# A change to a kernel

A Trainium2 kernel in raw Bass. Each change is traced through the code before it is run; then its result is given, and at the end why.

## The inputs

From the reference program:

~~~python
kernel_name = 'mk_audio_tower_d1_tok_audfeat512_r4_81dd2d'
~~~

The reference program's inputs, by name, type and shape:

~~~text
x: float32 [32, 125, 24]
L0_tok_W: float32 [128, 120]
L0_tok_b: float32 [128]
L0_tok_gamma: float32 [128]
L0_tok_beta: float32 [128]
L0_attn_Wq: float32 [128, 128]
L0_attn_bq: float32 [128]
L0_attn_Wk: float32 [128, 128]
L0_attn_bk: float32 [128]
L0_attn_Wv: float32 [128, 128]
L0_attn_bv: float32 [128]
L0_attn_Wo: float32 [128, 128]
L0_attn_bo: float32 [128]
L0_ffn_gate_w: float32 [16, 128]
L0_ffn_re_w1: float32 [16, 128, 512]
L0_ffn_re_b1: float32 [16, 512]
L0_ffn_re_w2: float32 [16, 512, 128]
L0_ffn_re_b2: float32 [16, 128]
L0_ffn_se_w1: float32 [2, 128, 512]
L0_ffn_se_b1: float32 [2, 512]
L0_ffn_se_w2: float32 [2, 512, 128]
L0_ffn_se_b2: float32 [2, 128]
~~~

## The kernel

This version passes the check below. Parts that the changes do not touch are left out, as marked.

~~~python
from contextlib import ExitStack
import concourse.bass as bass
from concourse import mybir
P = 128
F32 = mybir.dt.float32
ALU = mybir.AluOpType
ACT = mybir.ActivationFunctionType
AX = mybir.AxisListType
# ... lines 9 to 15 stand in the diff
    for name, width in groups:
        out[name] = (at, at + width)
        at += width
# ... lines 19 to 23 left out
def build(nc, xT, tok_w, columns, wide, rows, re_w1, re_w2, se_w1, se_w2, re_b2, se_b2, re_b1, out):
    D, B, T = xT.shape
    CTX = tok_w.shape[0] // D
    S = T - CTX + 1
    C = tok_w.shape[1]
    H, DH = 8, 16
    HP = 2 * DH
    G = H * HP // P
    E, _, F = re_w1.shape
    SH = se_w1.shape[0]
    EX = E + SH
    FB = F // P
# ... lines 36 to 41 stand in the diff
    NT = (K * N + E * (TS - 1)) // TS
    WE = F + FB + FB * C
    U = 8
    PRE = 4
# ... lines 46 to 49 left out
    wide_at, wide_n = spans(WIDE)
    row_at, row_n = spans(ROWS)
    with ExitStack() as ctx:
        def sb(name, shape):
            return ctx.enter_context(nc.sbuf_tensor(name, shape, F32))
        def sem(name):
            return ctx.enter_context(nc.semaphore(name))
        cols_sb = sb("cols_sb", [P, col_n])
        wide_sb = sb("wide_sb", [P, wide_n])
        rows_sb = sb("rows_sb", [1, row_n])
        tokw_sb = sb("tokw_sb", [CTX * D, C])
# ... lines 61 to 67 stand in the diff
        x2_all = store[0:S, :].rearrange("p (b c) -> p b c", b=B)
        y_all = sb("y_all", [S, B, C])
        bn_st = sb("bn_st", [P, NCH, 6])
# ... lines 71 to 105 left out
        x2t = sb("x2t", [P, 2, S])
        BE = B * E
        pick = w_flat[0:S, 0:K * BE].rearrange("s (k b e) -> s k b e", k=K, b=B)
        logits, left, hit = (w_flat[0:S, (K + n) * BE:(K + n + 1) * BE].rearrange("s (b e) -> s b e", b=B)
                             for n in range(3))
        h_flat = hg_t[:, :, :, :].rearrange("p n f t -> p (n f t)")
        chosen = h_flat[0:S, 0:BE].rearrange("s (b e) -> s b e", b=B)
        upto = h_flat[0:S, BE:3 * BE].rearrange("s (n b e) -> s n b e", n=2, b=B)
        top = sb("top", [S, K, B])
        first = sb("first", [S, B])
        zsum = sb("zsum", [S, B])
# ... lines 117 to 124 stand in the diff
        tile_pairs = sb("tile_pairs", [S, E, E])
        tile_at = sb("tile_at", [S, E])
        tile_end = sb("tile_end", [S, E])
        slot_at = sb("slot_at", [S, E])
# ... lines 129 to 141 stand in the diff
        yg = pad_v[:, 0:U * C].rearrange("p (n c) -> p n c", n=U)
        shared = x2_all
        back = w_flat[0:S, 0:8 * K * C].rearrange("s (n b k c) -> s n b k c", n=4, b=2, k=K)
        tokens = nc.dram_tensor("tokens", [N, C], F32, kind="Internal").ap()
        results = nc.dram_tensor("results", [1 + K * N + NT * TS, C], F32, kind="Internal").ap()
        ident = wide_sb[:, wide_at["ident"][0]:wide_at["ident"][1]]
        ident_s = ident[0:S, 0:S]
# ... lines 149 to 151 left out
        gate_w = wide_sb[:, wide_at["gate"][0]:wide_at["gate"][1]]
        head_of = wide_sb[:, wide_at["head_of"][0]:wide_at["head_of"][1]].rearrange("p (g h) -> p g h", g=G)
        rank = wide_sb[0:S, wide_at["rank"][0]:wide_at["rank"][1]]
        before = wide_sb[0:S, wide_at["before"][0]:wide_at["before"][0] + S]
        every = wide_sb[0:S, wide_at["every"][0]:wide_at["every"][0] + S]
# ... lines 157 to 162 stand in the diff
        ones = rows_sb[0:1, row_at["ones"][0]:row_at["ones"][0] + S]
        def column(name, n=0):
            at = col_at[name][0] + n
            return cols_sb[:, at:at + 1]
        ps = ctx.enter_context(nc.psum_tensor("ps", [P, 8, 512], F32))
# ... lines 168 to 171 left out
        w_in = sem("w_in")
        stored = sem("stored")
        pads_zero = sem("pads_zero")
# ... lines 175 to 229 left out
        x2t_sb = sem("x2t_sb")
        x2t_kept = sem("x2t_kept")
        lg_psum = sem("lg_psum")
        lg_sb = sem("lg_sb")
        gstep = sem("gstep")
# ... lines 235 to 240 stand in the diff
        b2_added = sem("b2_added")
        x2_kept = sem("x2_kept")
# ... lines 243 to 249 stand in the diff
        xg_in = [sem(f"xg_in{n}") for n in range(U)]
        w_t_sb = sem("w_t_sb")
        xg_psum = sem("xg_psum")
# ... lines 253 to 258 left out
        back_in = [sem(f"back_in{n}") for n in range(4)]
        part = sem("part")
        routed_added = sem("routed_added")
# ... lines 262 to 266 left out
        def after(eng, s, n, most=B, per=1):
            n = count(n, most)
            if n is not None:
                eng.wait_ge(s, n * per if per != 1 else n)
# ... lines 271 to 280 left out
        def lives(b):
            return not isinstance(b, int) or 0 <= b < B
        def pairs(eng, step, lag, lo):
            for i in range(lo):
                step(i, i % 2)
            with eng.Fori(lo, B - 1, 2) as i:
                for u in range(2):
                    step(i + u, u)
            for i in range(B, B + lag):
                step(i, i % 2)
# ... lines 291 to 299 stand in the diff
            lo = U
            hi = lo + (NT - 2 - lo) // U * U
            for i in range(-2, lo):
# ... lines 303 to 314 left out
        def _(sp):
            for i in range(CTX):
                sp.dma_start(xt_all[i * D:(i + 1) * D, :, :], xT[:, :, i:i + S]).then_inc(frames_in, 16)
            sp.dma_start(wide_sb[:, :], wide).then_inc(params_in, 16)
            sp.dma_start(rows_sb[:, :], rows).then_inc(params_in, 16)
            for e in range(0, E, 4):
                sp.dma_start(w_all[:, e:e + 4, 0:F], re_w1[e:e + 4].rearrange("e h f -> h e f")).then_inc(w_in, 16)
                for c in range(FB):
                    sp.dma_start(w_all[:, e:e + 4, F + FB + c * C:F + FB + (c + 1) * C],
                                 re_w2[e:e + 4, c * P:(c + 1) * P].rearrange("e p h -> p e h")).then_inc(w_in, 16)
            sp.dma_start(w_all[:, :, F:F + FB], re_b1).then_inc(w_in, 16)
# ... lines 326 to 337 stand in the diff
            def fetch(m, r):
                after(sp, routed_added, 2 * m - 6)
                sp.dma_start(back[:, r, :, :, :], items_y[:, bass.ds(2 * m, 2), :, :]).then_inc(back_in[r], 16)
# ... lines 341 to 344 left out
                    fetch(m + u, u)
            with sp.Fori(0, NCH) as c:
                sp.wait_ge(y_done, c + 1)
# ... lines 348 to 354 stand in the diff
            nc.gpsimd.memset(v_pad[:, :, :, :], 0.0).then_inc(pads_zero, 1)
# ... lines 356 to 361 stand in the diff
            pairs(pool, keep_h2, 0, 0)
# ... lines 363 to 370 stand in the diff
            def load(t):
                if t >= U:
                    pool.wait_ge(xg_psum, t - U + 1)
# ... lines 374 to 380 left out
            for t in range(U):
                load(t)
            for t in range(NT):
# ... lines 384 to 389 stand in the diff
            pe.wait_ge(tokw_in, 32)
            def tok_chunk(c, p):
                after(pe, tok_sb, c - 1, NCH)
                nc.tensor.matmul(ps[:, p, 0:CW], tokw_sb[:, :], xt_all[0:CTX * D, bass.ts(c, CB), :],
# ... lines 394 to 408 left out
            def slot(i, r):
# ... lines 410 to 418 left out
                def scores(half):
# ... lines 420 to 425 left out
                    for j in (2 * half, 2 * half + 1):
                        for g in range(G):
                            rows_j = slice(HP * j, HP * j + HP)
                            mm = nc.tensor.matmul(ps[0:S, j, g * S:(g + 1) * S], q_t[rows_j, (r + 1) % 2, g, :],
                                                  k_t[rows_j, (r + 1) % 4, g, :], start=True, stop=True)
                    mm.then_inc(s_psum, 1)
                def turn_prob(half):
# ... lines 433 to 438 left out
                    for n in range(4):
                        mm = nc.tensor.transpose(ps[0:S, 4 + half, n * S:(n + 1) * S],
                                                 prob[:, r % 2, half, n, :], ident_s)
                    mm.then_inc(p_t_psum, 1)
                scores(0)
                if lives(i + 3):
# ... lines 445 to 447 left out
                    nc.tensor.transpose(ps[:, M0, 0:S], xln[:, (r + 3) % 2, :], ident_s).then_inc(x_t_psum, 1)
                scores(1)
                if lives(i - 1):
# ... lines 451 to 454 left out
                    for g in range(G):
                        mm = nc.tensor.transpose(ps[0:S, M1, g * P:(g + 1) * P], o_pad[:, (r + 3) % 2, g, :], ident)
                    mm.then_inc(o_psum, 1)
                if lives(i + 3):
# ... lines 459 to 461 left out
                    for g in range(G):
                        mm = nc.tensor.matmul(ps[:, M0, g * S:(g + 1) * S], wk[:, g, :], xlnt[:, (r + 3) % 2, :],
                                              start=True, stop=True)
                    mm.then_inc(k_psum, 1)
                turn_prob(0)
                turn_prob(1)
                if lives(i - 1):
# ... lines 469 to 471 left out
                    nc.tensor.transpose(ps[:, M0, 0:S], onorm[:, (r + 3) % 2, :, :].rearrange("s h d -> s (h d)"),
                                        ident_s).then_inc(o_t_psum, 1)
                if lives(i + 2):
# ... lines 475 to 477 left out
                    for g in range(G):
                        mm = nc.tensor.matmul(ps[0:S, M1, 256:256 + H], k_t[:, (r + 2) % 4, g, :], head_of[:, g, :],
                                              start=(g == 0), stop=(g == G - 1))
                    mm.then_inc(ks_psum, 1)
                if lives(i):
# ... lines 483 to 485 left out
                    for g in range(G):
                        mm = nc.tensor.matmul(ps[:, 4 + g, 0:4 * S],
                                              v_pad[:, r, 4 * g:4 * g + 4, :].rearrange("s h d -> s (h d)"),
                                              probs[:, g, :, :], start=True, stop=True)
                    mm.then_inc(pv_psum, 1)
                if lives(i + 2):
# ... lines 492 to 494 left out
                    for g in range(G):
                        mm = nc.tensor.transpose(ps[:, M0, g * S:(g + 1) * S],
                                                 qpad[:, r % 2, g * 4:(g + 1) * 4, :].rearrange("s h d -> s (h d)"),
                                                 ident_s)
                    mm.then_inc(q_t_psum, 1)
# ... lines 500 to 509 left out
                    nc.tensor.matmul(ps[0:S, M1, 0:2 * C], xlnt[:, (r + 3) % 2, :], wqv,
                                     start=True, stop=True).then_inc(qv_psum, 1)
            slots(pe, slot)
# ... lines 513 to 519 stand in the diff
                    after(pe, lg_sb, b - 2)
                    nc.tensor.matmul(ps[0:S, 3 - p, 0:E], x2t[:, 1 - p, :], gate_w,
                                     start=True, stop=True).then_inc(lg_psum, 1)
            pairs(pe, gate_step, 1, 4)
            pe.wait_ge(w_in, W_ALL)
            pe.wait_ge(x2t_kept, B)
            pe.wait_ge(lg_sb, B)
            def chunk(c):
                for e in range(SH):
                    for fb in range(FB):
                        after(pe, f1_sb, c * (SH * FB) + (e * FB + fb - FB + 1), 10 ** 6)
                        nc.tensor.matmul(ps[:, fb, 0:CW], w1_sb[:, e, fb * P:(fb + 1) * P],
                                         xt_all[:, bass.ts(c, CB), :], start=True, stop=True).then_inc(f1_psum, 1)
                after(pe, shared_sb, c, 10 ** 6)
                for s in range(CB):
                    for e in range(SH):
                        if s == 0:
                            pe.wait_ge(f1_sb, c * (SH * FB) + (e + 1) * FB)
                        for fb in range(FB):
                            mm = nc.tensor.matmul(ps[0:S, 4, s * C:(s + 1) * C], act_t[:, e, fb, s * S:(s + 1) * S],
                                                  w2_sb[:, e, fb, :], start=(e == 0 and fb == 0),
                                                  stop=(e == SH - 1 and fb == FB - 1))
                mm.then_inc(f2_psum, 1)
            chunk(0)
            chunk(1)
            pe.wait_ge(chosen_ok, 1)
            flat = chosen[:, :, :].rearrange("s b e -> s (b e)")
            nc.tensor.matmul(ps[0:S, 6, 0:B * E], before, flat, start=True, stop=True).then_inc(ranks_psum, 1)
# ... lines 548 to 559 stand in the diff
                    t, q = i + 2, (r + 2) % U
                    pe.wait_ge(xg_in[q], rounds(t, q, 1))
                    after(pe, xg_sb, t - 1, NT)
                    nc.tensor.transpose(ps[:, q % 2, 0:TS], xg[:, q, :], ident).then_inc(xg_psum, 1)
                if has(i + 1):
# ... lines 565 to 568 left out
                    for fb in range(FB):
                        mm = nc.tensor.matmul(ps[:, 2 + q % 2, fb * TS:(fb + 1) * TS], w_t[:, q % 4, fb * P:(fb + 1) * P],
                                              xg_t[:, q % 4, :], start=True, stop=True)
                    mm.then_inc(up_psum, 1)
                if has(i):
                    pe.wait_ge(up_sb, i + 1)
                    after(pe, yg_sb, i - 1, NT)
                    for fb in range(FB):
                        at = F + FB + fb * C
                        mm = nc.tensor.matmul(ps[:, 4 + r % 2, 0:C], hg_t[:, r % 4, fb, :], w_t[:, r % 4, at:at + C],
                                              start=(fb == 0), stop=(fb == FB - 1))
# ... lines 580 to 598 stand in the diff
            act.dma_start(cols_sb[:, :], columns).then_inc(tokw_in, 16)
            act.wait_ge(tokw_in, 32)
            with act.Fori(0, NCH - 1, 2) as c0:
                for u in range(2):
                    c = c0 + u
                    act.wait_ge(tok_psum, c + 1)
                    nc.scalar.activation(hid_t[:, bass.ts(c, CB), :].rearrange("p b s -> p (b s)"), ps[:, u, 0:CW],
                                         ACT.Relu, bias=column("tok_b")).then_inc(tok_sb, 1)
            act.wait_ge(bn_var, 1)
            nc.scalar.activation(bn_t[:, 1:2], bn_t[:, 0:1], ACT.Sqrt).then_inc(bn_std, 1)
            def keep_y(b, p):
                act.wait_ge(y_psum, b + 1)
                nc.scalar.copy(y_all[:, b, :], ps[0:S, 2 + p, 0:C]).then_inc(y_sb, 1)
# ... lines 612 to 616 left out
            nc.scalar.copy(bo_v[:, :], ps[0:1, M1, 0:C]).then_inc(bo_sb, 1)
            def slot(i, r):
                def exp(half):
                    b = i + 1
                    if lives(b):
                        act.wait_ge(s_sub, 2 * b + half + 1)
                        x = prob[:, (r + 1) % 2, half, :, :]
                        nc.scalar.activation(x, x, ACT.Exp).then_inc(s_exp, 1)
# ... lines 625 to 631 left out
                if lives(i + 3):
# ... lines 633 to 635 left out
                    nc.scalar.copy(xlnt[:, (r + 3) % 2, :], ps[:, M0, 0:S]).then_inc(x_t_sb, 1)
                exp(0)
                if lives(i + 3):
# ... lines 639 to 641 left out
                    for g in range(G):
                        nc.scalar.activation(k_t[:, (r + 3) % 4, g, :], ps[:, M0, g * S:(g + 1) * S], ACT.Relu,
                                             bias=column("bk", g)).then_inc(k_sb, 1)
                keep_prob_t(0)
                keep_prob_t(1)
                if lives(i - 1):
# ... lines 648 to 650 left out
                    nc.scalar.copy(o_t[:, (r + 3) % 2, :], ps[:, M0, 0:S]).then_inc(o_t_sb, 1)
                exp(1)
                if lives(i):
# ... lines 654 to 656 left out
                    for j in (0, 1):
                        rows_j = slice(HP * j, HP * j + HP)
                        cp = nc.scalar.copy(o_pad[rows_j, r % 2, :, :], ps[rows_j, 4:6, j * S:(j + 1) * S])
                    cp.then_inc(o_low, 1)
# ... lines 661 to 667 left out
            act.wait_ge(var2, 1)
            nc.scalar.activation(std2[:, :], rstd2[:, :], ACT.Sqrt).then_inc(std2_ok, 1)
# ... lines 670 to 696 stand in the diff
                    act.wait_ge(up_psum, t + 1)
                    after(act, down_psum, t - 3, NT)
                    for fb in range(FB):
                        g = nc.scalar.activation(hg_t[:, q % 4, fb, :], ps[:, 2 + q % 2, fb * TS:(fb + 1) * TS], ACT.Gelu,
# ... lines 701 to 713 stand in the diff
            dve.wait_ge(tokw_in, 32)
            for c in range(NCH):
                dve.wait_ge(tok_sb, c + 1)
                v.bn_stats(bn_st[:, c, :], hid_t[:, c * CB:(c + 1) * CB, :].rearrange("p b s -> p (b s)"))\
                 .then_inc(tok_stats, 1)
            dve.wait_ge(tok_stats, NCH)
            v.bn_aggr(bn_mv[:, :], bn_st[:, :, :]).then_inc(bn_step, 1)
            dve.wait_ge(bn_step, 1)
            v.tensor_scalar(bn_t[:, 0:1], bn_mv[:, 1:2], BN_EPS, None, ALU.add).then_inc(bn_var, 1)
            dve.wait_ge(bn_std, 1)
            v.reciprocal(bn_t[:, 2:3], bn_t[:, 1:2]).then_inc(bn_step, 1)
            dve.wait_ge(bn_step, 2)
            v.tensor_tensor(bn_t[:, 2:3], bn_t[:, 2:3], column("tok_gamma"), ALU.mult).then_inc(bn_step, 1)
            dve.wait_ge(bn_step, 3)
            v.scalar_tensor_tensor(bn_t[:, 3:4], bn_mv[:, 0:1], bn_t[:, 2:3], column("tok_beta"),
                                   ALU.mult, ALU.subtract).then_inc(bn_step, 1)
            dve.wait_ge(bn_step, 4)
            def join_stats(mean, var, done, ready):
                v.tensor_tensor(mean[:, :], st_all[:, :, 1], st_all[:, :, 4], ALU.add).then_inc(ln_step, 1)
                v.tensor_tensor(half_gap[:, :], st_all[:, :, 1], st_all[:, :, 4], ALU.subtract).then_inc(ln_step, 1)
                dve.wait_ge(ln_step, done + 2)
                v.tensor_scalar(mean[:, :], mean[:, :], 0.5, None, ALU.mult).then_inc(ln_step, 1)
                v.scalar_tensor_tensor(half_gap[:, :], half_gap[:, :], 0.25 * C, half_gap[:, :],
                                       ALU.mult, ALU.mult).then_inc(ln_step, 1)
                dve.wait_ge(ln_step, done + 4)
                v.tensor_tensor(var[:, :], st_all[:, :, 2], st_all[:, :, 5], ALU.add).then_inc(ln_sum, 1)
                dve.wait_ge(ln_sum, done // 2 + 1)
                v.tensor_tensor(var[:, :], var[:, :], half_gap[:, :], ALU.add).then_inc(ln_sum, 1)
                dve.wait_ge(ln_sum, done // 2 + 2)
                v.tensor_scalar(var[:, :], var[:, :], 1.0 / C, LN_EPS, ALU.mult, ALU.add).then_inc(ready, 1)
            def y_step(b, p):
                if lives(b):
                    after(dve, y_psum, b - 1)
                    v.tensor_scalar(yt[:, p, :], hid_t[:, b, :], bn_t[:, 2:3], bn_t[:, 3:4],
                                    ALU.mult, ALU.subtract).then_inc(yt_sb, 1)
# ... lines 749 to 755 left out
            pairs(dve, y_step, 2, 4)
            dve.wait_ge(y_stats, B)
            join_stats(mean1, rstd1, 0, var1)
# ... lines 759 to 765 stand in the diff
                    if not lives(b):
                        return
# ... lines 768 to 771 left out
                    v.tensor_reduce(top4, scores, AX.X, ALU.max).then_inc(s_max, 1)
                    dve.wait_ge(s_max, 2 * b + half + 1)
                    v.tensor_tensor(prob[:, (r + 1) % 2, half, :, :].rearrange("s (j g) t -> s j g t", g=G), scores,
                                    top4.unsqueeze(3).broadcast_to([S, 2, G, S]), ALU.subtract).then_inc(s_sub, 1)
                row_max(0)
                if lives(i - 1):
# ... lines 778 to 780 left out
                    v.reciprocal(orec[:, (r + 3) % 2, :], o[:, :, DH]).then_inc(o_rec, 1)
                    dve.wait_ge(o_rec, b + 1)
                    after(dve, o_t_psum, b - 1)
                    v.tensor_tensor(onorm[:, (r + 3) % 2, :, :], o[:, :, 0:DH],
                                    orec[:, (r + 3) % 2, :].unsqueeze(2).broadcast_to([S, H, DH]),
                                    ALU.mult).then_inc(o_sb, 1)
                row_max(1)
                if lives(i + 2):
                    b = i + 2
                    dve.wait_ge(ks_psum, b + 1)
                    v.tensor_scalar(kden[:, r % 2, :], ps[0:S, M1, 256:256 + H], ATT_EPS, None,
                                    ALU.add).then_inc(ks_read, 1)
                    dve.wait_ge(ks_read, b + 1)
                    v.reciprocal(krec[:, r % 2, :], kden[:, r % 2, :]).then_inc(ks_rec, 1)
# ... lines 795 to 797 left out
                    v.scalar_tensor_tensor(qpad[:, r % 2, :, 0:DH], q_sb[:, r % 2, :, :], 0.0,
                                           krec[:, r % 2, :].unsqueeze(2).broadcast_to([S, H, DH]),
                                           ALU.max, ALU.mult).then_inc(q_scaled, 1)
                if lives(i):
# ... lines 802 to 804 left out
                    for j in (2, 3):
                        rows_j = slice(HP * j, HP * j + HP)
                        cp = v.tensor_copy(o_pad[rows_j, r % 2, :, :], ps[rows_j, 4:6, j * S:(j + 1) * S])
                    cp.then_inc(o_high, 1)
                if lives(i - 1):
# ... lines 810 to 812 left out
                    v.tensor_tensor(h2[:, (r + 3) % 2, :], ps[0:S, M1, 0:C], y_all[:, b, :],
                                    ALU.add).then_inc(h2_sb, 1)
# ... lines 815 to 818 left out
                if lives(i + 4):
                    b = i + 4
                    after(dve, x_t_psum, b - 1)
                    v.tensor_scalar(xln[:, r % 2, :], y_all[:, b, :], mean1[:, bass.ds(b, 1)],
                                    rstd1[:, bass.ds(b, 1)], ALU.subtract, ALU.mult).then_inc(x_ln, 1)
                if lives(i + 3):
# ... lines 825 to 827 left out
                    v.tensor_tensor(q_sb[:, (r + 3) % 2, :, :].rearrange("s h d -> s (h d)"), ps[0:S, M1, 0:C], bq,
                                    ALU.add).then_inc(qv_sb, 1)
# ... lines 830 to 837 left out
            v.reciprocal(rstd2[:, :], std2[:, :]).then_inc(rstd2_ok, 1)
            dve.wait_ge(rstd2_ok, 1)
            def gate_step(b, p):
                if lives(b):
                    after(dve, x2t_psum, b - 1)
                    after(dve, x2_kept, b - 1)
                    v.tensor_scalar(x2[:, p, :], y_all[:, b, :], mean2[:, bass.ds(b, 1)], rstd2[:, bass.ds(b, 1)],
                                    ALU.subtract, ALU.mult).then_inc(x2_sb, 1)
                if lives(b - 2):
                    dve.wait_ge(lg_psum, b - 1)
                    v.tensor_copy(logits[:, b - 2, :], ps[0:S, 2 + p, 0:E]).then_inc(lg_sb, 1)
# ... lines 849 to 851 left out
            def then(ins):
                steps[0] += 1
                ins.then_inc(gstep, 1)
                dve.wait_ge(gstep, steps[0])
            wide3 = [S, B, E]
            then(v.tensor_copy(left[:, :, :], logits[:, :, :]))
            for k in range(K):
# ... lines 859 to 863 left out
                then(v.tensor_tensor(pick[:, k, :, :], hit[:, :, :], first[:, :].unsqueeze(2).broadcast_to(wide3),
                                     ALU.is_equal))
                then(v.scalar_tensor_tensor(left[:, :, :], pick[:, k, :, :], -3.0e38, left[:, :, :],
                                            ALU.mult, ALU.add))
# ... lines 868 to 873 stand in the diff
            then(v.tensor_copy(upto[:, 0, :, :], cnt))
            a, d = 0, 1
            while d < B:
                then(v.tensor_tensor(upto[:, 1 - a, d:B, :], upto[:, a, d:B, :], upto[:, a, 0:B - d, :], ALU.add))
# ... lines 878 to 893 left out
            for k in range(K):
                then(v.tensor_tensor(hit[:, :, :], pick[:, k, :, :], upto[:, o, :, :], ALU.mult))
                then(v.tensor_reduce(slot_f[:, k, :], hit[:, :, :], AX.X, ALU.add))
            then(v.tensor_scalar(slot_tile[:, :, :], slot_f[:, :, :], 1.0 / TS, -(TS - 1) / (2.0 * TS),
# ... lines 898 to 916 stand in the diff
            then(v.tensor_scalar(token_of[:, :], token_of[:, :], MAGIC, None, ALU.add))
            then(v.tensor_scalar(token_of[:, :], token_of[:, :], MAGIC, 0.0, ALU.subtract, ALU.max))
            v.tensor_copy(token_u[:, :], token_of[:, :]).then_inc(items_ok, 1)
            v.tensor_copy(item_u[:, :], item_of[:, :]).then_inc(items_ok, 1)
            ended = h_flat[0:1, 0:NT * (E - 1)].rearrange("o (t e) -> o t e", t=NT)
            then(v.tensor_tensor(ended, tile_end[0:1, 0:E - 1].unsqueeze(1).broadcast_to([1, NT, E - 1]),
                                 numbers[0:1, 0:NT].unsqueeze(2).broadcast_to([1, NT, E - 1]), ALU.is_le))
# ... lines 924 to 951 stand in the diff
                    e = dve.value_load(tile_u[0:1, bass.ds(t, 1)], min_val=0, max_val=E - 1)
                    after(dve, down_psum, t - 3, NT)
# ... lines 954 to 956 left out
                    v.tensor_copy(xg_t[:, q % 4, :], ps[:, q % 2, 0:TS]).then_inc(xg_sb, 1)
                if has(i):
                    dve.wait_ge(down_psum, i + 1)
                    if not (isinstance(i, int) and i < U):
# ... lines 961 to 976 stand in the diff
                                                 y_all[:, b, :], ALU.mult, ALU.add)
                    if k < K - 1:
                        ins.then_inc(part, 1)
# ... lines 980 to 991 stand in the diff
                v.tensor_tensor(y_all[:, seqs, :], y_all[:, seqs, :], shared[:, seqs, :], ALU.add).then_inc(y_done, 1)
def kernel(**inputs):
    import numpy as np
# ... lines 995 to 998 left out
    H, DH = 8, 16
    C = a["L0_tok_W"].shape[0]
    E, _, F = a["L0_ffn_re_w1"].shape
    B, T, D = a["x"].shape
# ... lines 1003 to 1007 left out
    S, K = T - a["L0_tok_W"].shape[1] // D + 1, 4
    NT = (K * B * S + E * (P - 1)) // P
# ... lines 1010 to 1015 stand in the diff
    b1 = a["L0_ffn_se_b1"].reshape(-1, P).T
    re_b1 = a["L0_ffn_re_b1"].reshape(E, F // P, P).transpose(2, 0, 1)
    columns = np.concatenate([a["L0_tok_b"][:, None], a["L0_tok_gamma"][:, None], a["L0_tok_beta"][:, None],
                              padded_heads(a["L0_attn_bk"]).reshape(2, P).T, b1, a["L0_attn_bv"][:, None]], axis=1)
    wide = np.concatenate([padded_heads(a["L0_attn_Wk"].T), a["L0_attn_Wq"].T, a["L0_attn_Wv"].T, a["L0_attn_Wo"].T,
                           a["L0_ffn_gate_w"].T, np.eye(P, dtype=f32),
                           head_of.transpose(1, 0, 2).reshape(P, 2 * H),
                           np.broadcast_to(np.arange(E, 0, -1, dtype=f32), (P, E)),
                           np.triu(np.ones((P, P), f32), 1), np.ones((P, P), f32),
# ... lines 1025 to 1031 stand in the diff
              "rows": rows, "re_w1": a["L0_ffn_re_w1"], "re_w2": a["L0_ffn_re_w2"], "se_w1": a["L0_ffn_se_w1"],
              "se_w2": a["L0_ffn_se_w2"], "re_b2": a["L0_ffn_re_b2"], "se_b2": a["L0_ffn_se_b2"], "re_b1": re_b1}
    arrays = {k: np.ascontiguousarray(v) for k, v in arrays.items()}
# ... lines 1035 to 1039 left out
~~~

## The check

Each version is built for the chip and then run in the instruction-level simulator with its race detector on. The run must end, and the outputs must be finite and agree with the reference within bounds. A version can fail by a data race, a semaphore race, a deadlock, NaN or inf, wrong values, a read of memory that it has not written, or a refusal by the build. The simulator fills memory that was never written with NaN and refuses most reads of bytes that still belong to an earlier tile.

## Change 1, to the kernel above

~~~diff
--- before.py
+++ after.py
@@ -9,7 +9,7 @@
 COLUMNS = [("tok_b", 1), ("tok_gamma", 1), ("tok_beta", 1), ("bk", 2), ("b1", 8), ("bv", 1)]
 WIDE = [("wk", 256), ("wqv", 256), ("wo", 128), ("gate", 16), ("ident", 128), ("head_of", 16), ("rank", 16),
         ("before", 128), ("every", 128), ("before_e", 256), ("bq", 128), ("numbers", 136), ("item_no", 128),
-        ("spare_no", 136)]
+        ("spare_no", 136), ("difference", 128)]
 ROWS = [("bo", 128), ("ones", 128)]
 def spans(groups):
     at, out = 0, {}
@@ -36,6 +36,7 @@
     K = 4
     CB = 4
     NCH = B // CB
+    QR = P // CB
     CW = CB * S
     N = B * S
     TS = P
@@ -61,7 +62,6 @@
         w_all = sb("w_all", [P, E, WE])
         w1_sb = sb("w1_sb", [P, SH, F])
         w2_sb = sb("w2_sb", [P, SH, FB, C])
-        b2_sb = sb("b2_sb", [EX, C])
         xt_all = sb("xt_all", [P, B, S])
         store = sb("store", [P, B * C])
         hid_t = store[:, 0:B * S].rearrange("p (b s) -> p b s", b=B)
@@ -117,8 +117,8 @@
         zrec = sb("zrec", [S, B])
         gate_v = sb("gate_v", [S, K, B])
         comb = sb("comb", [S, B, EX])
-        comb_b = sb("comb_b", [S, 2, EX])
-        comb_t = sb("comb_t", [EX, 2, S])
+        comb_b = sb("comb_b", [S, 2, CB, QR])
+        comb_t = sb("comb_t", [P, 2, S])
         act_t = sb("act_t", [P, 2, FB, CW])
         total = sb("total", [S, E])
         tiles_of = sb("tiles_of", [S, E])
@@ -129,13 +129,15 @@
         slot_f = sb("slot_f", [S, K, B])
         slot_tile = sb("slot_tile", [S, K, B])
         slot_row = sb("slot_row", [S, K, B])
+        row_bias = slot_row[:, :, :].rearrange("s k b -> s (k b)")
         tile_e = sb("tile_e", [1, NT])
         tile_u = ctx.enter_context(nc.sbuf_tensor("tile_u", [1, NT], mybir.dt.int32))
         item_of = sb("item_of", [P, NT])
         token_of = sb("token_of", [P, NT])
         item_u = ctx.enter_context(nc.sbuf_tensor("item_u", [P, NT], mybir.dt.uint32))
         token_u = ctx.enter_context(nc.sbuf_tensor("token_u", [P, NT], mybir.dt.uint32))
-        row_hot = h_flat[0:S, 0:4 * TS].rearrange("s (n r) -> s n r", n=4)
+        b2_sb = h_flat[:, 0:CB * C].rearrange("p (n c) -> p n c", n=CB)
+        row_sign = h_flat[0:S, 0:4 * TS].rearrange("s (n r) -> s n r", n=4)
         tile_hot = h_flat[0:S, 4 * TS:4 * TS + 4 * NT].rearrange("s (n t) -> s n t", n=4)
         xg = sb("xg", [P, U, C])
         xg_t = sb("xg_t", [P, 4, TS])
@@ -157,6 +159,7 @@
         before_e = wide_sb[0:S, wide_at["before_e"][0]:wide_at["before_e"][1]].rearrange("p (e f) -> p e f", e=E)
         numbers = wide_sb[:, wide_at["numbers"][0]:wide_at["numbers"][1]]
         item_no = wide_sb[0:S, wide_at["item_no"][0]:wide_at["item_no"][1]]
+        difference = wide_sb[:, wide_at["difference"][0]:wide_at["difference"][1]]
         spare_no = wide_sb[:, wide_at["spare_no"][0]:wide_at["spare_no"][1]]
         bq = wide_sb[0:S, wide_at["bq"][0]:wide_at["bq"][1]]
         bo = rows_sb[0:1, row_at["bo"][0]:row_at["bo"][1]]
@@ -235,6 +238,8 @@
         g_diff = sem("g_diff")
         g_exp = sem("g_exp")
         cb_sb = sem("cb_sb")
+        b2_zero = sem("b2_zero")
+        b2_in = sem("b2_in")
         cbt_psum = sem("cbt_psum")
         cbt_sb = sem("cbt_sb")
         b2_psum = sem("b2_psum")
@@ -243,7 +248,11 @@
         chosen_ok = sem("chosen_ok")
         ranks_psum = sem("ranks_psum")
         tokens_out = sem("tokens_out")
+        rows_ok = sem("rows_ok")
+        sign_sb = sem("sign_sb")
         hot_sb = sem("hot_sb")
+        sums_sb = sem("sums_sb")
+        found_psum = sem("found_psum")
         items_psum = sem("items_psum")
         items_ok = sem("items_ok")
         tiles_ok = sem("tiles_ok")
@@ -291,9 +300,9 @@
         def items(eng, step):
             for n in range(4):
                 step(n, n)
-            with eng.Fori(4, K * B - 4 - 3, 4) as n:
-                for u in range(4):
-                    step(n + u, u)
+            with eng.Fori(4, K * B - 4 - 7, 8) as n:
+                for u in range(8):
+                    step(n + u, u % 4)
             for n in range(K * B - 4, K * B):
                 step(n, n % 4)
         def slots_of_tiles(eng, slot):
@@ -326,12 +335,14 @@
             sp.dma_start(w1_sb[:, :, :], se_w1.rearrange("e h f -> h e f")).then_inc(w_in, 16)
             sp.dma_start(w2_sb[:, :, :, :].rearrange("p e c h -> p (e c) h"),
                          se_w2.rearrange("e (c p) h -> p (e c) h", p=P)).then_inc(w_in, 16)
-            sp.dma_start(b2_sb[0:E, :], re_b2).then_inc(w_in, 16)
-            sp.dma_start(b2_sb[E:EX, :], se_b2).then_inc(w_in, 16)
             with sp.Fori(0, NCH) as c:
                 sp.wait_ge(x2_kept, c * CB + CB)
                 sp.dma_start(tokens.rearrange("(b s) c -> s b c", s=S)[:, bass.ts(c, CB), :],
                              x2_all[:, bass.ts(c, CB), :]).then_inc(tokens_out, 16)
+            sp.wait_ge(b2_zero, 1)
+            for s in range(CB):
+                sp.dma_start(b2_sb[s * QR:s * QR + E, s, :], re_b2).then_inc(b2_in, 16)
+                sp.dma_start(b2_sb[s * QR + E:s * QR + EX, s, :], se_b2).then_inc(b2_in, 16)
             for r in range(U):
                 sp.wait_ge(yg_out[r], 16 * ((NT - r + U - 1) // U))
             items_y = results[1:1 + K * N, :].rearrange("(b s k) c -> s b k c", s=S, k=K)
@@ -348,7 +359,7 @@
                 sp.dma_start(out.rearrange("b t c -> t b c")[:, bass.ts(c, CB), :],
                              y_all[:, bass.ts(c, CB), :]).then_inc(stored, 16)
             sp.wait_ge(stored, 16 * NCH)
-        W_ALL = 16 * (E // 4 * (1 + FB) + 1 + 4)
+        W_ALL = 16 * (E // 4 * (1 + FB) + 3)
         @block.gpsimd
         def _(pool):
             nc.gpsimd.memset(qpad[:, :, :, :], 0.0).then_inc(pads_zero, 1)
@@ -356,6 +367,7 @@
             pool.wait_ge(pads_zero, 2)
             nc.gpsimd.memset(v_pad[:, :, :, DH:DH + 1], 1.0).then_inc(pads_zero, 1)
             nc.gpsimd.memset(comb[:, :, :], 1.0 / SH).then_inc(pads_zero, 1)
+            nc.gpsimd.memset(comb_b[:, :, :, :], 0.0).then_inc(pads_zero, 1)
             def keep_h2(b, p):
                 pool.wait_ge(h2_sb, b + 1)
                 nc.gpsimd.tensor_copy(y_all[:, b, :], h2[:, p, :]).then_inc(h2_kept, 1)
@@ -363,8 +375,6 @@
             def step(b, p):
                 pool.wait_ge(x2_sb, b + 1)
                 nc.gpsimd.tensor_copy(x2_all[:, b, :], x2[:, p, :]).then_inc(x2_kept, 1)
-                pool.wait_ge(x2t_sb, b + 1)
-                nc.gpsimd.tensor_copy(xt_all[:, b, :], x2t[:, p, :]).then_inc(x2t_kept, 1)
             pairs(pool, step, 0, 0)
             pool.wait_ge(tokens_out, 16 * NCH)
             pool.wait_ge(items_ok, 2)
@@ -384,6 +394,7 @@
                 save(t)
                 if t + U < NT:
                     load(t + U)
+            nc.gpsimd.memset(b2_sb[:, :, :], 0.0).then_inc(b2_zero, 1)
         @block.tensor
         def _(pe):
             pe.wait_ge(frames_in, 16 * CTX)
@@ -513,7 +524,7 @@
             def gate_step(b, p):
                 if lives(b):
                     pe.wait_ge(x2_sb, b + 1)
-                    after(pe, x2t_sb, b - 1)
+                    after(pe, x2t_kept, b - 1)
                     nc.tensor.transpose(ps[:, p, 0:S], x2[:, p, :], ident_s).then_inc(x2t_psum, 1)
                 if lives(b - 1):
                     pe.wait_ge(x2t_sb, b)
@@ -548,12 +559,15 @@
             nc.tensor.matmul(ps[0:S, 7, 0:B * E], every, flat, start=True, stop=True).then_inc(ranks_psum, 1)
             chunk(2)
             def item_step(n, p):
-                pe.wait_ge(hot_sb, 2 * n + 2)
+                pe.wait_ge(sign_sb, n + 1)
+                pe.wait_ge(hot_sb, n + 1)
                 start = isinstance(n, int) and n == 0
                 stop = isinstance(n, int) and n == K * B - 1
-                nc.tensor.matmul(ps[:, 5, 0:NT], row_hot[:, p, :], tile_hot[:, p, :],
+                nc.tensor.matmul(ps[:, 5, 0:NT], row_sign[:, p, :], tile_hot[:, p, :],
                                  start=start, stop=stop).then_inc(items_psum, 1)
             items(pe, item_step)
+            pe.wait_ge(sums_sb, 1)
+            nc.tensor.matmul(ps[:, 7, 0:NT], difference, item_of[:, :], start=True, stop=True).then_inc(found_psum, 1)
             chunk(3)
             def slot(i, r):
                 if has(i + 2):
@@ -580,19 +594,28 @@
                     mm.then_inc(down_psum, 1)
             slots_of_tiles(pe, slot)
             pe.wait_ge(yg_sb, NT)
-            def bias_step(b, p):
-                if lives(b):
-                    pe.wait_ge(cb_sb, b + 1)
-                    after(pe, cbt_sb, b - 1)
-                    nc.tensor.transpose(ps[0:EX, 4 + p, 0:S], comb_b[:, p, :], ident_s).then_inc(cbt_psum, 1)
-                if lives(b - 1):
-                    pe.wait_ge(cbt_sb, b)
-                    after(pe, b2_added, b - 2)
-                    nc.tensor.matmul(ps[0:S, 7 - p, 0:C], comb_t[:, 1 - p, :], b2_sb[:, :],
+            def turn_weights(m):
+                pe.wait_ge(cb_sb, m + 1)
+                after(pe, cbt_sb, m, 10 ** 6)
+                for p in range(2):
+                    mm = nc.tensor.transpose(ps[:, 5, p * S:(p + 1) * S],
+                                             comb_b[:, p, :, :].rearrange("s b e -> s (b e)"), ident_s)
+                mm.then_inc(cbt_psum, 1)
+            def biases(m):
+                pe.wait_ge(cbt_sb, m + 1)
+                pe.wait_ge(b2_in, 16 * 2 * CB)
+                after(pe, b2_added, 2 * m, 10 ** 6)
+                for p in range(2):
+                    nc.tensor.matmul(ps[0:S, 6 + p, 0:CB * C], comb_t[:, p, :],
+                                     b2_sb[:, :, :].rearrange("p n c -> p (n c)"),
                                      start=True, stop=True).then_inc(b2_psum, 1)
-            pairs(pe, bias_step, 1, 4)
-            for c in range(PRE, NCH):
-                chunk(c)
+            def last_chunk(m):
+                turn_weights(m)
+                chunk(m + PRE)
+                biases(m)
+            last_chunk(0)
+            with pe.Fori(1, NCH - PRE) as m:
+                last_chunk(m)
         @block.scalar
         def _(act):
             act.dma_start(tokw_sb[:, :], tok_w).then_inc(tokw_in, 16)
@@ -670,27 +693,38 @@
             def keep_x2t(b, p):
                 act.wait_ge(x2t_psum, b + 1)
                 after(act, lg_psum, b - 1)
-                after(act, x2t_kept, b - 1)
                 nc.scalar.copy(x2t[:, p, :], ps[:, p, 0:S]).then_inc(x2t_sb, 1)
+                nc.scalar.copy(xt_all[:, b, :], ps[:, p, 0:S]).then_inc(x2t_kept, 1)
             pairs(act, keep_x2t, 0, 2)
-            def chunk(c):
+            def gate_exps():
+                act.wait_ge(g_diff, 2)
+                nc.scalar.activation(left[:, :, :], left[:, :, :], ACT.Exp).then_inc(g_exp, 1)
+                nc.scalar.activation(gate_v[:, :, :], gate_v[:, :, :], ACT.Exp).then_inc(g_exp, 1)
+                act.wait_ge(g_diff, 3)
+                nc.scalar.activation(gate_v[:, :, :], gate_v[:, :, :], ACT.Exp).then_inc(g_exp, 1)
+            def chunk(c, between):
                 for e in range(SH):
                     after(act, f2_psum, c, 10 ** 6)
                     for fb in range(FB):
                         act.wait_ge(f1_psum, c * (SH * FB) + (e * FB + fb + 1))
                         nc.scalar.activation(act_t[:, e, fb, :], ps[:, fb, 0:CW], ACT.Gelu,
                                              bias=column("b1", e * FB + fb)).then_inc(f1_sb, 1)
+                if between is not None:
+                    between()
                 act.wait_ge(f2_psum, c + 1)
-                nc.scalar.activation(shared[:, c * CB:(c + 1) * CB, :].rearrange("s b c -> s (b c)"),
+                nc.scalar.activation(shared[:, bass.ts(c, CB), :].rearrange("s b c -> s (b c)"),
                                      ps[0:S, 4, 0:CB * C], ACT.Copy, scale=1.0 / SH).then_inc(shared_sb, 1)
             act.wait_ge(tokens_out, 16 * NCH)
-            for c in range(PRE):
-                chunk(c)
-            act.wait_ge(g_diff, 2)
-            nc.scalar.activation(left[:, :, :], left[:, :, :], ACT.Exp).then_inc(g_exp, 1)
-            nc.scalar.activation(gate_v[:, :, :], gate_v[:, :, :], ACT.Exp).then_inc(g_exp, 1)
-            act.wait_ge(g_diff, 3)
-            nc.scalar.activation(gate_v[:, :, :], gate_v[:, :, :], ACT.Exp).then_inc(g_exp, 1)
+            chunk(0, None)
+            chunk(1, gate_exps)
+            chunk(2, None)
+            def item_step(n, p):
+                act.wait_ge(rows_ok, 1)
+                after(act, items_psum, n - 3, K * B)
+                nc.scalar.activation(row_sign[:, p, :], numbers[0:S, 0:TS], ACT.Sign,
+                                     bias=row_bias[:, bass.ds(n, 1)]).then_inc(sign_sb, 1)
+            items(act, item_step)
+            chunk(3, None)
             def slot(i, r):
                 if has(i + 1):
                     t, q = i + 1, (r + 1) % U
@@ -701,13 +735,14 @@
                                                  bias=w_t[:, q % 4, F + fb:F + fb + 1])
                     g.then_inc(up_sb, 1)
             slots_of_tiles(act, slot)
-            def keep_comb_t(b, p):
-                act.wait_ge(cbt_psum, b + 1)
-                after(act, b2_psum, b - 1)
-                nc.scalar.copy(comb_t[:, p, :], ps[0:EX, 4 + p, 0:S]).then_inc(cbt_sb, 1)
-            pairs(act, keep_comb_t, 0, 2)
-            for c in range(PRE, NCH):
-                chunk(c)
+            def last_chunk(m):
+                act.wait_ge(cbt_psum, m + 1)
+                after(act, b2_psum, 2 * m, 10 ** 6)
+                nc.scalar.copy(comb_t[:, :, :].rearrange("p n s -> p (n s)"), ps[:, 5, 0:2 * S]).then_inc(cbt_sb, 1)
+                chunk(m + PRE, None)
+            last_chunk(0)
+            with act.Fori(1, NCH - PRE) as m:
+                last_chunk(m)
         @block.vector
         def _(dve):
             v = nc.vector
@@ -759,7 +794,7 @@
             dve.wait_ge(std1_ok, 1)
             v.reciprocal(rstd1[:, :], std1[:, :]).then_inc(rstd1_ok, 1)
             dve.wait_ge(rstd1_ok, 1)
-            dve.wait_ge(pads_zero, 4)
+            dve.wait_ge(pads_zero, 5)
             def slot(i, r):
                 def row_max(half):
                     b = i + 1
@@ -868,6 +903,28 @@
             then(v.tensor_tensor(chosen[:, :, :], pick[:, 0, :, :], pick[:, 1, :, :], ALU.add))
             then(v.tensor_tensor(chosen[:, :, :], chosen[:, :, :], pick[:, 2, :, :], ALU.add))
             v.tensor_tensor(chosen[:, :, :], chosen[:, :, :], pick[:, 3, :, :], ALU.add).then_inc(chosen_ok, 1)
+            v.tensor_tensor(left[:, :, :], logits[:, :, :], top[:, 0, :].unsqueeze(2).broadcast_to(wide3),
+                            ALU.subtract).then_inc(g_diff, 1)
+            v.tensor_tensor(gate_v[:, :, :], top[:, :, :], top[:, 0, :].unsqueeze(1).broadcast_to([S, K, B]),
+                            ALU.subtract).then_inc(g_diff, 1)
+            dve.wait_ge(g_exp, 2)
+            then(v.tensor_reduce(zsum[:, :], left[:, :, :], AX.X, ALU.add))
+            then(v.reciprocal(zrec[:, :], zsum[:, :]))
+            then(v.tensor_tensor(gate_v[:, :, :], gate_v[:, :, :], zrec[:, :].unsqueeze(1).broadcast_to([S, K, B]),
+                                 ALU.mult))
+            then(v.tensor_copy(first[:, :], gate_v[:, 0, :]))
+            v.tensor_tensor(gate_v[:, :, :], gate_v[:, :, :], first[:, :].unsqueeze(1).broadcast_to([S, K, B]),
+                            ALU.subtract).then_inc(g_diff, 1)
+            dve.wait_ge(g_exp, 3)
+            then(v.tensor_reduce(zsum[:, :], gate_v[:, :, :].rearrange("s k b -> s b k"), AX.X, ALU.add))
+            then(v.reciprocal(zrec[:, :], zsum[:, :]))
+            then(v.tensor_tensor(gate_v[:, :, :], gate_v[:, :, :], zrec[:, :].unsqueeze(1).broadcast_to([S, K, B]),
+                                 ALU.mult))
+            for k in range(K):
+                dst = comb[:, :, 0:E] if k == 0 else hit[:, :, :]
+                then(v.tensor_tensor(dst, pick[:, k, :, :], gate_v[:, k, :].unsqueeze(2).broadcast_to(wide3), ALU.mult))
+                if k:
+                    then(v.tensor_tensor(comb[:, :, 0:E], comb[:, :, 0:E], hit[:, :, :], ALU.add))
             dve.wait_ge(ranks_psum, 2)
             cnt = ps[0:S, 7, 0:B * E].rearrange("s (b e) -> s b e", e=E)
             rank_in = ps[0:S, 6, 0:B * E].rearrange("s (b e) -> s b e", e=E)
@@ -898,19 +955,19 @@
                                  ALU.mult, ALU.add))
             then(v.tensor_scalar(slot_tile[:, :, :], slot_tile[:, :, :], MAGIC, None, ALU.add))
             then(v.tensor_scalar(slot_tile[:, :, :], slot_tile[:, :, :], MAGIC, None, ALU.subtract))
-            then(v.scalar_tensor_tensor(slot_row[:, :, :], slot_tile[:, :, :], -float(TS), slot_f[:, :, :],
-                                        ALU.mult, ALU.add))
-            row_at_n = slot_row[:, :, :].rearrange("s k b -> s (k b)")
+            then(v.scalar_tensor_tensor(slot_row[:, :, :], slot_tile[:, :, :], float(TS), slot_f[:, :, :],
+                                        ALU.mult, ALU.subtract))
+            v.tensor_scalar(slot_row[:, :, :], slot_row[:, :, :], 0.5, None, ALU.add).then_inc(rows_ok, 1)
             tile_at_n = slot_tile[:, :, :].rearrange("s k b -> s (k b)")
             def item_step(n, p):
                 after(dve, items_psum, n - 3, K * B)
-                v.tensor_scalar(row_hot[:, p, :], numbers[0:S, 0:TS], row_at_n[:, bass.ds(n, 1)], None,
-                                ALU.is_equal).then_inc(hot_sb, 1)
                 v.tensor_scalar(tile_hot[:, p, :], numbers[0:S, 0:NT], tile_at_n[:, bass.ds(n, 1)],
                                 item_no[:, bass.ds(n, 1)], ALU.is_equal, ALU.mult).then_inc(hot_sb, 1)
             items(dve, item_step)
             dve.wait_ge(items_psum, K * B)
-            found = ps[:, 5, 0:NT]
+            v.tensor_copy(item_of[:, :], ps[:, 5, 0:NT]).then_inc(sums_sb, 1)
+            dve.wait_ge(found_psum, 1)
+            found = ps[:, 7, 0:NT]
             then(v.scalar_tensor_tensor(item_of[:, :], found, 0.0, spare_no, ALU.is_equal, ALU.mult))
             then(v.tensor_scalar(token_of[:, :], found, 1.0 / K, -(K + 1) / (2.0 * K), ALU.mult, ALU.add))
             then(v.tensor_tensor(item_of[:, :], item_of[:, :], found, ALU.add))
@@ -924,28 +981,6 @@
             then(v.tensor_reduce(tile_e[:, :], ended, AX.X, ALU.add))
             v.tensor_copy(tile_u[:, :], tile_e[:, :]).then_inc(tiles_ok, 1)
             dve.wait_ge(tiles_ok, 1)
-            v.tensor_tensor(left[:, :, :], logits[:, :, :], top[:, 0, :].unsqueeze(2).broadcast_to(wide3),
-                            ALU.subtract).then_inc(g_diff, 1)
-            v.tensor_tensor(gate_v[:, :, :], top[:, :, :], top[:, 0, :].unsqueeze(1).broadcast_to([S, K, B]),
-                            ALU.subtract).then_inc(g_diff, 1)
-            dve.wait_ge(g_exp, 2)
-            then(v.tensor_reduce(zsum[:, :], left[:, :, :], AX.X, ALU.add))
-            then(v.reciprocal(zrec[:, :], zsum[:, :]))
-            then(v.tensor_tensor(gate_v[:, :, :], gate_v[:, :, :], zrec[:, :].unsqueeze(1).broadcast_to([S, K, B]),
-                                 ALU.mult))
-            then(v.tensor_copy(first[:, :], gate_v[:, 0, :]))
-            v.tensor_tensor(gate_v[:, :, :], gate_v[:, :, :], first[:, :].unsqueeze(1).broadcast_to([S, K, B]),
-                            ALU.subtract).then_inc(g_diff, 1)
-            dve.wait_ge(g_exp, 3)
-            then(v.tensor_reduce(zsum[:, :], gate_v[:, :, :].rearrange("s k b -> s b k"), AX.X, ALU.add))
-            then(v.reciprocal(zrec[:, :], zsum[:, :]))
-            then(v.tensor_tensor(gate_v[:, :, :], gate_v[:, :, :], zrec[:, :].unsqueeze(1).broadcast_to([S, K, B]),
-                                 ALU.mult))
-            for k in range(K):
-                dst = comb[:, :, 0:E] if k == 0 else hit[:, :, :]
-                then(v.tensor_tensor(dst, pick[:, k, :, :], gate_v[:, k, :].unsqueeze(2).broadcast_to(wide3), ALU.mult))
-                if k:
-                    then(v.tensor_tensor(comb[:, :, 0:E], comb[:, :, 0:E], hit[:, :, :], ALU.add))
             def slot(i, r):
                 if has(i + 2):
                     t, q = i + 2, (r + 2) % U
@@ -961,16 +996,6 @@
                         dve.wait_ge(yg_out[r], rounds(i, r, 0))
                     v.tensor_copy(yg[:, r, :], ps[:, 4 + r % 2, 0:C]).then_inc(yg_sb, 1)
             slots_of_tiles(dve, slot)
-            def bias_step(b, p):
-                if lives(b):
-                    after(dve, cbt_psum, b - 1)
-                    v.tensor_copy(comb_b[:, p, :], comb[:, b, :]).then_inc(cb_sb, 1)
-                if lives(b - 2):
-                    d = b - 2
-                    dve.wait_ge(b2_psum, d + 1)
-                    v.tensor_tensor(y_all[:, d, :], ps[0:S, 6 + p, 0:C], y_all[:, d, :], ALU.add).then_inc(b2_added, 1)
-            pairs(dve, bias_step, 2, 4)
-            dve.wait_ge(b2_added, B)
             def combine(b, r, half):
                 for k in range(K):
                     ins = v.scalar_tensor_tensor(y_all[:, b, :], back[:, r, half, k, :], gate_v[:, k, bass.ds(b, 1)],
@@ -980,12 +1005,24 @@
                         dve.wait_ge(part, b * (K - 1) + (k + 1))
                     else:
                         ins.then_inc(routed_added, 1)
-            with dve.Fori(0, B - 7, 8) as b:
+            def part_of_tail(m):
+                after(dve, cbt_psum, m, 10 ** 6)
+                for p in range(2):
+                    cp = v.tensor_copy(comb_b[:, p, :, 0:EX], comb[:, bass.ds(8 * m + CB * p, CB), :])
+                cp.then_inc(cb_sb, 1)
                 for u in range(8):
                     if u % 2 == 0:
-                        dve.wait_ge(back_in[u // 2], b * 2 + 16)
-                    combine(b + u, u // 2, u % 2)
-            dve.wait_ge(routed_added, B)
+                        dve.wait_ge(back_in[u // 2], 16 * m + 16)
+                    combine(8 * m + u, u // 2, u % 2)
+                dve.wait_ge(routed_added, 8 * m + 8)
+                for p in range(2):
+                    dve.wait_ge(b2_psum, 2 * m + p + 1)
+                    seqs = y_all[:, bass.ds(8 * m + CB * p, CB), :].rearrange("s b c -> s (b c)")
+                    v.tensor_tensor(seqs, ps[0:S, 6 + p, 0:CB * C], seqs, ALU.add).then_inc(b2_added, 1)
+            part_of_tail(0)
+            with dve.Fori(1, B // 8) as m:
+                part_of_tail(m)
+            dve.wait_ge(b2_added, NCH)
             for c in range(NCH):
                 dve.wait_ge(shared_sb, c + 1)
                 seqs = slice(c * CB, (c + 1) * CB)
@@ -1010,6 +1047,8 @@
     item_no = np.zeros((P, K, B), f32)
     item_no[0:S] = 1 + (np.arange(B)[None, None, :] * S + np.arange(S)[:, None, None]) * K + np.arange(K)[None, :, None]
     item_no = item_no.reshape(P, K * B)
+    difference = 0.5 * (np.eye(P, dtype=f32) - np.eye(P, k=1, dtype=f32))
+    difference[P - 1, 0] = 0.5
     head_of = np.zeros((2, P, H), f32)
     for h in range(H):
         head_of[h // 4, 32 * (h % 4):32 * (h % 4) + DH, h] = 1.0
@@ -1025,7 +1064,8 @@
                            np.broadcast_to(np.tril(np.ones((E, E), f32), -1).reshape(1, -1), (P, E * E)),
                            np.broadcast_to(a["L0_attn_bq"], (P, C)),
                            np.broadcast_to(np.arange(NT, dtype=f32), (P, NT)), item_no,
-                           1 + K * B * S + P * np.arange(NT, dtype=f32)[None, :] + np.arange(P, dtype=f32)[:, None]],
+                           1 + K * B * S + P * np.arange(NT, dtype=f32)[None, :] + np.arange(P, dtype=f32)[:, None],
+                           difference],
                           axis=1)
     rows = np.concatenate([a["L0_attn_bo"], np.ones(P, f32)])[None, :]
     arrays = {"xT": a["x"].transpose(2, 0, 1), "tok_w": a["L0_tok_W"].T, "columns": columns, "wide": wide,
~~~

### Trace

1. The diff, in its order.
- WIDE gains `difference` (128); `QR = P // CB` is added.
- `b2_sb` moves into `h_flat[:, 0:CB*C]`. `comb_b` becomes [S,2,CB,QR] and `comb_t` becomes [P,2,S].
- `row_bias` views `slot_row`; `row_sign` replaces `row_hot` in `h_flat`.
- New semaphores: `b2_zero`, `b2_in`, `rows_ok`, `sign_sb`, `sums_sb`, `found_psum`.
- `items` is unrolled by 8.
- SP loads `b2_sb` late, and `W_ALL` changes.
- Pool zeroes `comb_b` early and `b2_sb` late, and drops the `xt_all` copy.
- PE: `gate_step` wait, items, `found` in bank 7, and tail with banks 5, 6, 7.
- ACT: `xt_all` copy, `gate_exps` inside chunk 1, `Sign`, tail.
- DVE: gate softmax moved ahead of ranks, items, new tail.
- Host: `difference` is appended.

2. Sizes. `numbers` has 136 columns, so NT = 136. With K = 4 and E = 16 this fits B = 32, S = 121. Then NCH = 8, CW = 484, BE = 512. `b1` with 8 columns and `act_t` [P,2,FB,CW] give SH = 2, FB = 4, EX = 18. QR = 32 ≥ 18. Growth per partition is +512 (wide) + 880 (`comb_b`) − 512 (`b2_sb`) = 880 bytes. The total cannot be formed because allocations are left out.

3. Does the item loop still cover each n once? `range(4)` gives 0..3. `Fori(4, 117, 8)` starts at 4, 12, ..., 116, covering 4..123, and the tail gives 124..127. The slot `u % 4` equals n % 4, since the bases are multiples of 4. Covered.

4. Item handshakes. ACT and DVE both wait `items_psum` for n − 3 before refilling slot n % 4. The previous user is matmul n − 4, whose completion makes the count n − 3. PE waits `sign_sb` n + 1 and `hot_sb` n + 1, and `hot_sb` now rises once per n. At n = 127 both reach 128, which matches.

5. Is the sign encoding right? `slot_row` = tile·128 − slot = −row, then +0.5. `Sign(r − row + 0.5)` is −1 for r < row and +1 otherwise, never 0. For m ≥ 1, column m of `difference` has +0.5 at row m and −0.5 at row m − 1, so `found[m]` = (sums[m] − sums[m−1])/2, the item at row m. For m = 0 it is (sums[0] + sums[127])/2; the other items cancel, leaving row 0's item. One tile's sum is below 128·15489, about 1.98 million, so integers and halves are exact in fp32. Empty rows give exactly 0 and `is_equal` works.

6. Could ACT overwrite `chosen` (`h_flat` 0:512) too soon? PE's rank matmuls read it. DVE passes `ranks_psum` 2 before issuing `rows_ok`, and ACT waits `rows_ok`. `tile_hot` at 512:1056 overlaps `upto`, whose last use ends in a `then` before `slot_tile`. `ended` overwrites both only after `items_psum` 128. Closed.

7. `found` into bank 7: DVE read `cnt` there before `sums_sb`, and PE waits `sums_sb`. PE reads `item_of`; DVE rewrites it after `found_psum` 1. Chunk 3 uses banks 0 to 4 meanwhile, so no bank meets two engines.

8. Can `gate_exps` deadlock? ACT issues chunk 1's eight Gelus first, so PE can finish chunk 1 and issue `f2_psum` 2. PE then waits `chosen_ok`, which DVE gives before the gate code. DVE needs only `g_exp` there and reaches `ranks_psum` afterwards. ACT waits only `g_diff` 2 and 3. No cycle. The second `gate_v` exp runs after DVE's subtract issued `g_diff` 3.

9. Does the moved softmax clobber anything? It writes `left`, `hit`, `gate_v`, `first`, `zsum`, `zrec`, `comb`. The printed code after it rewrites `hit` before reading it and keeps `pick`. Lines 878 to 893 are left out, so a use of `left` or `first` there cannot be judged. All listed DVE dependences carry `then` waits.

10. `xt_all` by ACT: it follows `x2t_psum` b + 1, and frames were last read by token matmuls whose `tok_psum` ACT already waited for. PE refills bank p after `x2t_kept` b − 1, thus after both copies of b − 2. The Trainium skill says ACT is strict FIFO but treats same-engine data dependence with care; here neither copy depends on the other. The `x2t_sb` b − 1 wait was also met in the previous gate step. PE waits `x2t_kept` 32, reached.

11. Weight count: 4·(1+4) = 20, plus `re_b1`, `w1`, `w2`, makes 23, which is `E//4*(1+FB)+3`. `pads_zero` now has five increments and DVE waits 5, covering `comb_b`.

12. Does the `b2_sb` memset hit live `hg_t`? It comes after `save(NT - 1)`. The wait inside `save` is left out, but it stores `yg`, which DVE fills only after `down_psum`. PE uses `b2_sb` after `b2_in` 16·8 = 128, and SP issues eight loads after `b2_zero`. Rows 18..31 of each block are zero on both sides. Pool never waits for SP's later work, so SP can proceed.

13. Tail, m = 0. DVE copies two groups of four into `comb_b`, `cb_sb` = 1. PE transposes each [121,128] into bank 5 columns 0..241; earlier readers of bank 5 ended by `yg_sb` NT. ACT copies to `comb_t`, `cbt_sb` = 1. PE runs chunk 4, then the bias matmuls [128,121]·[128,512] into banks 6 and 7, each exactly one bank. DVE waits `b2_psum` 1, 2 and raises `b2_added` to 2.

14. m = 1 and m = 3. DVE waits `cbt_psum` m before refilling `comb_b`. PE waits `cbt_sb` m before bank 5; ACT waits `b2_psum` 2m before `comb_t`; PE waits `b2_added` 2m before banks 6 and 7. At m = 3 these are 3, 3, 6, 6; the final `b2_added` is 8 = NCH. PE's biases(m) needs nothing from DVE's m + 1, so the ring moves.

15. `back_in` waits 16m + 16 equal the old `b*2+16` at b = 8m. SP's `fetch` waits `routed_added` 2m − 6, raised by `combine` before DVE blocks on biases. `routed_added` 8m + 8 orders the bias add behind the eight sums on `y_all`. Chunks 5 to 7 with a register c keep the counts 8c + 4e + fb − 3.

16. Every printed chain closes. The riskiest new access is the memset and reload of `b2_sb` inside `hg_t`, closed by `save` following `yg_sb` and by `pe.wait_ge(b2_in, 16 * 2 * CB)`. The left-out rank lines and the space total remain small risks. The forecast is a pass.

Verdict before the run: it passes the check (chance of passing: 85 in 100).

### Result

The version passed the check.

## Why change 1 passed

A near version failed with a data race:

~~~text
PsumBankConflict: PSUM bank conflict (core 0): PE WRITE(ps) and the earlier PE WRITE(ps) both use PSUM bank 6, partitions 0-31, and nothing orders them: the earlier instruction is PE instruction #2656 and engine PE is only synchronized with PE instructions through #2623. PSUM collision: two Tensor Engine matmuls from different row tiles (stationary operands at SBUF partitions 0 and 32, tiling mode 32x128) write the same PSUM bank quadrant (partitions 0-120 and 0-120) without ordering. The PE array runs different row tiles of one tiling mode concurrently; on trn2 this is NRT error 1004 (PSUM_COLLISION) at 4 or more fp32 columns per matmul and silently wrong sums at 1-2 columns.
[cut]
~~~

From that version to this one (the hunks that bear on the fault; 2 others are left out):

~~~diff
--- before.py
+++ after.py
@@ -63,5 +63,4 @@
         w1_sb = sb("w1_sb", [P, SH, F])
         w2_sb = sb("w2_sb", [P, SH, FB, C])
-        b2_sb = sb("b2_sb", [P, C])
         xt_all = sb("xt_all", [P, B, S])
         store = sb("store", [P, B * C])
@@ -138,4 +137,5 @@
         item_u = ctx.enter_context(nc.sbuf_tensor("item_u", [P, NT], mybir.dt.uint32))
         token_u = ctx.enter_context(nc.sbuf_tensor("token_u", [P, NT], mybir.dt.uint32))
+        b2_sb = h_flat[:, 0:CB * C].rearrange("p (n c) -> p n c", n=CB)
         row_sign = h_flat[0:S, 0:4 * TS].rearrange("s (n r) -> s n r", n=4)
         tile_hot = h_flat[0:S, 4 * TS:4 * TS + 4 * NT].rearrange("s (n t) -> s n t", n=4)
@@ -334,11 +336,12 @@
             sp.dma_start(w2_sb[:, :, :, :].rearrange("p e c h -> p (e c) h"),
                          se_w2.rearrange("e (c p) h -> p (e c) h", p=P)).then_inc(w_in, 16)
-            for s in range(CB):
-                sp.dma_start(b2_sb[s * QR:s * QR + E, :], re_b2).then_inc(w_in, 16)
-                sp.dma_start(b2_sb[s * QR + E:s * QR + EX, :], se_b2).then_inc(w_in, 16)
             with sp.Fori(0, NCH) as c:
                 sp.wait_ge(x2_kept, c * CB + CB)
                 sp.dma_start(tokens.rearrange("(b s) c -> s b c", s=S)[:, bass.ts(c, CB), :],
                              x2_all[:, bass.ts(c, CB), :]).then_inc(tokens_out, 16)
+            sp.wait_ge(b2_zero, 1)
+            for s in range(CB):
+                sp.dma_start(b2_sb[s * QR:s * QR + E, s, :], re_b2).then_inc(b2_in, 16)
+                sp.dma_start(b2_sb[s * QR + E:s * QR + EX, s, :], se_b2).then_inc(b2_in, 16)
             for r in range(U):
                 sp.wait_ge(yg_out[r], 16 * ((NT - r + U - 1) // U))
@@ -392,4 +395,5 @@
                 if t + U < NT:
                     load(t + U)
+            nc.gpsimd.memset(b2_sb[:, :, :], 0.0).then_inc(b2_zero, 1)
         @block.tensor
         def _(pe):
@@ -600,11 +604,10 @@
             def biases(m):
                 pe.wait_ge(cbt_sb, m + 1)
+                pe.wait_ge(b2_in, 16 * 2 * CB)
                 after(pe, b2_added, 2 * m, 10 ** 6)
                 for p in range(2):
-                    for s in range(CB):
-                        rows_s = slice(s * QR, s * QR + EX)
-                        mm = nc.tensor.matmul(ps[0:S, 6 + p, s * C:(s + 1) * C], comb_t[rows_s, p, :],
-                                              b2_sb[rows_s, :], start=True, stop=True)
-                    mm.then_inc(b2_psum, 1)
+                    nc.tensor.matmul(ps[0:S, 6 + p, 0:CB * C], comb_t[:, p, :],
+                                     b2_sb[:, :, :].rearrange("p n c -> p (n c)"),
+                                     start=True, stop=True).then_inc(b2_psum, 1)
             def last_chunk(m):
                 turn_weights(m)
~~~

The bias add could most easily break in how four sequences share one PSUM bank. The passing `biases` issues one matmul per bank: `comb_t[:, p, :]` spans all 128 partitions against 512 columns of `b2_sb`, so no two row tiles meet. Its sums stay right because `b2_sb` is block-diagonal. Pool's memset clears `b2_sb`, then SP fills only `b2_sb[s * QR:s * QR + E, s, :]` and the two shared rows, after `b2_zero`. Foreign blocks therefore multiply zeros, and `b2_in` at 128 holds PE until all eight loads land.

The near version sliced `rows_s = slice(s * QR, s * QR + EX)`: 18 rows starting at partitions 0, 32, 64 and 96, four matmuls into different columns of bank `6 + p`. The message names bank 6 and stationary operands at partitions 0 and 32, so likely s = 0 and s = 1 with p = 0. Disjoint columns do not help. The rule, from the message and the Trainium skill's PSUM page: different row tiles of one tiling mode may not write one bank quadrant at the same time, and software must order them. Nothing stood between these matmuls.

On a chip. No chip run of this version is shown, and a pass in the simulator leaves that open.

The trace in hindsight. The forecast was right. Step 13 decided the bias path: it records the full [128,121]·[128,512] product per bank. It never asks about row tiles, the danger that the near run shows, and step 12 mentions zeros only for rows 18..31, not the off-diagonal blocks.

Step 9 is false in "All listed DVE dependences carry `then` waits": the subtractions into `left` and `gate_v` carry `g_diff`, and DVE continues on `g_exp` 2 and 3.

Steps 9, 12 and 16 leaned on left-out lines: the rank code and the wait in `save`. The pass settles those and the space doubt of step 2 for the simulator and build only.

To carry over. When small matmuls on partition slices starting at 0, 32, 64 and 96 write one PSUM bank, check for row-tile collisions even at disjoint columns. Where they are merged into one full-height matmul, check that every off-diagonal block is zeroed before the loads and the read.
